# A change to a kernel

A Trainium2 kernel in Tile for eight cores. Each change is traced through the code before it is run; then its result is given, and at the end why.

## The inputs

From the reference program:

~~~python
kernel_name = 'mk_adj_preln_d2_adj_r2_f6cdd2'
_drawn_inputs = setup_float32
def setup_float32(seed: int=0):
    np.random.seed(seed)
    _w = jnp.asarray
    def _rec_inputs():
        import jax
        import jax.numpy as jnp
        _gk = jax.random.key(0)
        x = -0.000929 + 1 * jax.random.normal(jax.random.fold_in(_gk, 1), (8192, 128), jnp.float32)
        _a = jax.random.bernoulli(jax.random.fold_in(_gk, 2), 0.000976562, (8192, 8192))
        _a = jnp.logical_or(_a, jnp.eye(8192, dtype=bool))
        _af = _a.astype(jnp.float32)
        adj = _af
        return (x, adj)
    x, adj = _rec_inputs()
    def _L0_gnn_setup():
        import jax, jax.numpy as jnp
        import numpy as np
        N = 4096
        D = 128
        EPS = 1e-07
        NEG = -1000000000.0
        key = jax.random.key(0)
        kx, ka, kb = jax.random.split(key, 3)
        x = jax.random.normal(kx, (N, D), dtype=jnp.float32)
        adj = jax.random.randint(ka, (N, N), 0, 2).astype(jnp.float32)
        adj = adj.at[jnp.arange(N), jnp.arange(N)].set(1.0)
        beta = jax.random.uniform(kb, (1,), dtype=jnp.float32)
        return {'x': x, 'adj': adj, 'beta': beta}
    _L0_gnn_all = _L0_gnn_setup()
    _L0_gnn_in = {k: v for k, v in _L0_gnn_all.items() if k in ('beta',)}
    del _L0_gnn_all
    def _L1_gnn_setup():
        import jax, jax.numpy as jnp
        import numpy as np
        K = 2
        NEG = -9000000000000000.0
        N, C, CO = (3072, 128, 128)
        def _ln(x, g, b, eps=1e-05):
            m = x.mean(-1, keepdims=True)
            v = ((x - m) ** 2).mean(-1, keepdims=True)
            return (x - m) / jnp.sqrt(v + eps) * g + b
        key = jax.random.key(0)
        ks = jax.random.split(key, 6)
        x = jax.random.normal(ks[0], (N, C), jnp.float32)
        adj = (jax.random.uniform(ks[1], (N, N)) < 0.01).astype(jnp.float32)
        ff0_w = jax.random.normal(ks[2], (K, C, C), jnp.float32) / np.float32(np.sqrt(C))
        ff1_w = jax.random.normal(ks[3], (K, CO, C), jnp.float32) / np.float32(np.sqrt(C))
        attn_w = jax.random.normal(ks[4], (K, 2 * C), jnp.float32) / np.float32(np.sqrt(2 * C))
        return dict(x=x, adj=adj, ff0_w=ff0_w, ff1_w=ff1_w, attn_w=attn_w, g1=jnp.ones((C,), jnp.float32), b1=jnp.zeros((C,), jnp.float32), g2=jnp.ones((C,), jnp.float32), b2=jnp.zeros((C,), jnp.float32))
    _L1_gnn_all = _L1_gnn_setup()
    _L1_gnn_in = {k: v for k, v in _L1_gnn_all.items() if k in ('ff0_w', 'ff1_w', 'attn_w', 'g1', 'b1', 'g2', 'b2')}
    del _L1_gnn_all
    return {'x': x, 'adj': adj, 'L0_gnn_beta': _L0_gnn_in['beta'], 'L1_gnn_ff0_w': _L1_gnn_in['ff0_w'], 'L1_gnn_ff1_w': _L1_gnn_in['ff1_w'], 'L1_gnn_attn_w': _L1_gnn_in['attn_w'], 'L1_gnn_g1': _L1_gnn_in['g1'], 'L1_gnn_b1': _L1_gnn_in['b1'], 'L1_gnn_g2': _L1_gnn_in['g2'], 'L1_gnn_b2': _L1_gnn_in['b2']}
def setup_float32(seed=0):
    import zlib
    import numpy as np
    out = dict(_drawn_inputs(seed))
    spreads = {'L1_gnn_g1': (1.0, 0.2),
     'L1_gnn_b1': (0.0, 0.1),
     'L1_gnn_g2': (1.0, 0.2),
     'L1_gnn_b2': (0.0, 0.1)}
    factors = {}
    for name, (base, spread) in spreads.items():
        noise = np.random.default_rng([zlib.crc32(name.encode()), seed]).standard_normal(out[name].shape)
        drawn = base * np.exp(spread * noise) if base else spread * noise
        out[name] = jnp.asarray(drawn.astype(out[name].dtype))
    for name, factor in factors.items():
        out[name] = (out[name] * factor).astype(out[name].dtype)
    return out
def setup_inputs():
    return {k: jnp.asarray(v).astype(jnp.bfloat16) for k, v in setup_float32(0).items()}
~~~

## The kernel

This version passes the check below. Parts that the changes do not touch are left out, as marked.

~~~python
import numpy as np
import ml_dtypes
import concourse.bass as bass
import concourse.tile as tile
from concourse import mybir
from concourse.kernels.custom_comms.mesh import tile_mesh_allgather_device
BF = mybir.dt.bfloat16
F32 = mybir.dt.float32
I32 = mybir.dt.int32
A = mybir.AluOpType
AF = mybir.ActivationFunctionType
AX = mybir.AxisListType
PSUM = bass.MemoryType.PSUM
GROUPS = [list(range(8))]
N, D, T = 8192, 128, 8
# ... lines 16 to 34 left out
def load_consts(tc, nc, pool, tp, psum, ins, k):
# ... lines 36 to 43 left out
    pc = psum.tile([128, 512], F32, name="po")
    nc.tensor.matmul(out=pc[:, 0:8], lhsT=raw[:, :], rhs=k.ident[0:8, 0:8], start=True, stop=True)
    col = tp.tile([128, 8], BF, name="col")
    colf = tp.tile([128, 8], F32, name="colf")
    nc.vector.tensor_copy(out=col[:], in_=pc[:, 0:8])
    nc.vector.tensor_copy(out=colf[:], in_=pc[:, 0:8])
    ones = tp.tile([128, 128], BF, name="ones")
    nc.vector.memset(ones[:], 1.0)
    k.onerow = pool.tile([1, 128], BF, name="onerow")
    nc.vector.memset(k.onerow[:], 1.0)
# ... lines 54 to 60 stand in the diff
    for src, dst, cst, g, which in ((w0, k.w0g, k.c0, 4, 0), (w1, k.w1g, k.c1, 6, 1)):
        pw = psum.tile([128, 512], F32, name="po")
        for h in range(2):
            nc.tensor.matmul(out=pw[:, 128 * h:128 * h + 128], lhsT=src[:, h, :], rhs=k.ident, start=True, stop=True)
# ... lines 65 to 92 stand in the diff
    k.mine = pool.tile([128, T * W1S], BF, name="mine1")
# ... lines 94 to 104 stand in the diff
    for t in range(T):
        nc.vector.bn_aggr(out=mv[:, t, :], in_=st[:, t, :])
# ... lines 107 to 113 stand in the diff
    nc.scalar.activation(out=uu[:], in_=uu[:], func=AF.Ln)
    nc.scalar.activation(out=ri[:], in_=uu[:], func=AF.Exp, scale=-0.5)
    nc.vector.tensor_tensor(out=rs[:], in0=uu[:], in1=rs[:], op=A.subtract)
    nc.scalar.activation(out=k.n[:], in_=rs[:], func=AF.Exp, scale=0.5)
    nc.vector.tensor_copy(out=m3[:, :, 128], in_=k.n[:])
# ... lines 119 to 121 left out
def dense(tc, nc, ins, k, every1, own_out):
    adj = ins["adj"]
    pid = nc.partition_id()
    with tc.tile_pool(name="dp", bufs=1) as dp, tc.tile_pool(name="dq", bufs=1, space=PSUM) as dq:
# ... lines 126 to 128 left out
        sto = dp.tile([128, T * 4], F32, name="dst")
        mine2 = dp.tile([128, T * W2C], BF, name="dm2")
        e3 = every1[:].rearrange("p c (t w) -> p (c t) w", w=W1C)
# ... lines 132 to 136 left out
        hiT = dp.tile([128, 128], BF, name="dhiT")
# ... lines 138 to 145 left out
        x1 = dp.tile([128, 128], F32, name="dx")
        hb = dp.tile([128, 128], BF, name="dhb")
        xh = dp.tile([128, 128], BF, name="dxh")
        row = dp.tile([128, W2C], BF, name="drow")
        sf = dp.tile([128, 4], F32, name="dsf")
# ... lines 151 to 154 left out
        pE = dq.tile([128, 512], F32, name="dpE")
# ... lines 156 to 172 left out
        with tc.tile_pool(name="dv", bufs=1) as dv:
            V = dv.tile([128, 64, 128], BF, name="dV")
# ... lines 175 to 183 left out
            with tc.For_i(0, T, 1) as t:
# ... lines 185 to 208 left out
                nc.vector.tensor_scalar(out=tmp[:], in0=x1[:], scalar1=m, scalar2=r, op0=A.subtract, op1=A.mult)
                nc.vector.tensor_scalar(out=tmp[:], in0=tmp[:], scalar1=0.0, scalar2=None, op0=A.max)
                nc.vector.tensor_copy(out=h2o[:, bass.ds(t * 128, 128)], in_=tmp[:])
                m, r = ln_stats(nc, dp, tmp[:], "d2")
# ... lines 213 to 220 stand in the diff
                    nc.vector.tensor_tensor(out=row[:, 129 + 2 * h:130 + 2 * h], in0=sf[:, 2 * h + 1:2 * h + 2], in1=row[:, 128 + 2 * h:129 + 2 * h], op=A.subtract)
                nc.vector.tensor_copy(out=mine2[:, bass.ds(t * W2C, W2C)], in_=row[:])
        with tc.tile_pool(name="dw", bufs=1) as dw:
            every2 = dw.tile([128, 8, T * W2C], BF, name="dev2")
            tile_mesh_allgather_device(tc, every2[:], mine2[:], "R p f -> S p R f", replica_groups=GROUPS)
            f3 = every2[:].rearrange("p c (t w) -> p (c t) w", w=W2C)
            with tc.For_i(0, T, 1) as t:
# ... lines 228 to 233 left out
                for h in range(2):
                    for c in range(16):
# ... lines 236 to 242 left out
                        nc.vector.scalar_tensor_tensor(out=w[:], in0=w[:], scalar=0.01, in1=w[:], op0=A.mult, op1=A.max)
                        nc.vector.tensor_scalar(out=am[:], in0=Am[:, s], scalar1=0.0, scalar2=None, op0=A.is_gt)
                        nc.vector.tensor_scalar(out=am[:], in0=am[:], scalar1=9e15, scalar2=-9e15, op0=A.mult, op1=A.add)
                        nc.vector.tensor_tensor(out=S[:, s], in0=w[:], in1=am[:], op=A.add)
                    softmax_t(lambda b, et: nc.tensor.matmul(out=pV[:, 0:128], lhsT=et, rhs=f3[:, b, 0:128], start=b == 0, stop=b == 63))
# ... lines 248 to 254 stand in the diff
                    nc.vector.tensor_scalar(out=hb[:], in0=tmp[:], scalar1=m, scalar2=r, op0=A.subtract, op1=A.mult)
                    nc.tensor.matmul(out=pE[:, 0:128], lhsT=hb[:], rhs=k.ident, start=True, stop=True)
                    nc.vector.tensor_copy(out=xh[:], in_=pE[:, 0:128])
                    nc.tensor.matmul(out=pE[:, 0:128], lhsT=xh[:], rhs=k.w1g[:, h, :], start=True, stop=True)
                    nc.vector.tensor_tensor(out=tmp[:], in0=pE[:, 0:128], in1=k.c1[:, h, :], op=A.add)
                    nc.vector.tensor_scalar(out=w[:, 0:128], in0=tmp[:], scalar1=0.0, scalar2=None, op0=A.min)
                    nc.scalar.activation(out=w[:, 0:128], in_=w[:, 0:128], func=AF.Exp)
                    nc.vector.scalar_tensor_tensor(out=tmp[:], in0=tmp[:], scalar=0.0, in1=w[:, 0:128], op0=A.max, op1=A.add)
                    nc.vector.tensor_scalar(out=tmp[:], in0=tmp[:], scalar1=-1.0, scalar2=0.5, op0=A.add, op1=A.mult)
                    nc.vector.tensor_tensor(out=x1[:], in0=x1[:], in1=tmp[:], op=A.add)
# ... lines 265 to 271 stand in the diff
U16 = mybir.dt.int16
def sparse_consts(tc, nc, pool, tp, t1, ins, k):
    k.beta = pool.tile([128, 1], F32, name="beta")
    bb = tp.tile([128, 1], BF, name="betab")
    nc.sync.dma_start(out=bb[:], in_=ins["L0_gnn_beta"][:].unsqueeze(0).to_broadcast([128, 1]))
# ... lines 277 to 292 left out
    k.ident = k.cat[:, 273:401]
# ... lines 294 to 316 left out
def gather(nc, t, k, out, g, rhs):
    for z in range(2):
        for hf in range(2):
            m = 2 * g + hf
            nc.tensor.matmul(out=out[64 * hf:64 * hf + 64, :], lhsT=selcols(t, k, m, z), rhs=rhs(2 * m + z), start=z == 0, stop=z == 1, tile_position=(0, 64 * hf), skip_group_check=True)
def own_pairs(tc, nc, tp, psum, k):
    for c in range(2):
        pa = psum.tile([128, 512], F32, name="po")
        for q in range(4):
            nc.tensor.matmul(out=pa[:, 128 * q:128 * q + 128], lhsT=k.hiT[:, 4 * c + q, :], rhs=k.hiTb[:, 4 * c + q, :], start=True, stop=True)
        nc.scalar.activation(out=k.Eown[:, 4 * c:4 * c + 4, :], in_=pa[:].rearrange("p (t i) -> p t i", t=4), func=AF.Exp)
        pd = psum.tile([128, 512], F32, name="po")
        for q in range(4):
            nc.tensor.matmul(out=pd[:, 128 * q:128 * q + 128], lhsT=k.adg[:, 4 * c + q, :], rhs=k.dsc, start=True, stop=True)
        mo = k.M[:, 4 * c:4 * c + 4, 16, :]
        nc.vector.tensor_copy(out=mo, in_=pd[:].rearrange("p (t i) -> p t i", t=4))
# ... lines 333 to 339 stand in the diff
            a.append(aq.tile([128, 1024], BF, name="aq"))
            o = 2048 * qd + 1024 * e
            nc.sync.dma_start(out=a[e][:], in_=adj[t * 128:t * 128 + 128, o:o + 1024])
        p = pw.tile([128, 512], F32, name="pw")
# ... lines 344 to 349 stand in the diff
    pp = pw.tile([128, 512], F32, name="pw")
    nc.tensor.matmul(out=pp[:, 0:64], lhsT=k.tri, rhs=af, start=True, stop=True)
    posm = fp.tile([128, 64], BF, name="posm")
    nc.vector.tensor_tensor(out=posm[:], in0=pp[:, 0:64], in1=af, op=A.mult)
    px = k.pxp.tile([128, 64, 40], BF, name="px")
# ... lines 355 to 360 stand in the diff
    gw = fp.tile([128, 16, 16], U16, name="gw")
# ... lines 362 to 368 stand in the diff
    GT = k.gtp.tile([128, 2048], BF, name="GT")
    E = bp.tile([128, 16, 128], BF, name="E")
    ns = bp.tile([128, 16], F32, name="ns")
    for g0, ng in PIECES:
        pv = pb.tile([128, 512], F32, name="pb")
        for g in range(g0, g0 + ng):
# ... lines 375 to 384 stand in the diff
            nc.tensor.matmul(out=pg[:, 128 * q:128 * q + 128], lhsT=V[:, 4 * pc + q, 0:128], rhs=k.ident, start=True, stop=True)
        if pc == 3:
# ... lines 387 to 392 stand in the diff
            g = 4 * pc + q
            nc.tensor.matmul(out=pS[:, 128 * q:128 * q + 128], lhsT=GT[:, 128 * g:128 * g + 128], rhs=k.hiTb[:, t, :], start=True, stop=True)
        nc.scalar.activation(out=E[:, 4 * pc:4 * pc + 4, :], in_=pS[:].rearrange("p (g i) -> p g i", i=128), func=AF.Exp)
# ... lines 396 to 401 stand in the diff
        nc.tensor.matmul(out=po[:, 0:129], lhsT=E[:, g, :], rhs=Vn[:, g, :], start=False, stop=g == 15)
    rd = bp.tile([128, 1], F32, name="rd")
    nc.vector.tensor_copy(out=k.den0[:, t:t + 1], in_=po[:, 128:129])
    nc.vector.reciprocal(out=rd[:], in_=po[:, 128:129])
# ... lines 406 to 408 left out
    mv = bp.tile([128, 2], F32, name="mv")
    mv2 = bp.tile([128, 2], F32, name="mv2")
    l1 = bp.tile([128, 4], F32, name="l1")
    u = bp.tile([128, 128], BF, name="u")
    nc.vector.bn_stats(out=st[:], in_=x1)
# ... lines 414 to 419 stand in the diff
    nc.scalar.activation(out=l1[:, 2:3], in_=l1[:, 0:1], func=AF.Exp, scale=-1.0)
    nc.scalar.activation(out=l1[:, 1:2], in_=l1[:, 0:1], func=AF.Exp, scale=-0.5)
    uT = bp.tile([128, 128], BF, name="uT")
# ... lines 423 to 473 stand in the diff
    st = bp.tile([128, 2, 6], F32, name="st")
    rs = bp.tile([128, 2], F32, name="rs")
# ... lines 476 to 487 stand in the diff
    nc.scalar.activation(out=rs[:], in_=mv[:, :, 1], func=AF.Ln, bias=k.eps[:])
    nc.scalar.activation(out=rs[:], in_=rs[:], func=AF.Exp, scale=-0.5)
    for h in range(2):
        nc.vector.tensor_scalar(out=z[:, h, :], in0=att[:, h, :], scalar1=mv[:, h, 0:1], scalar2=rs[:, h:h + 1], op0=A.subtract, op1=A.mult)
        nc.tensor.matmul(out=pz[:, 128 * h:128 * h + 128], lhsT=z[:, h, :], rhs=k.ident, start=True, stop=True)
# ... lines 493 to 502 left out
    nc.gpsimd.tensor_tensor(out=y[:, 0, :], in0=e[:, 0, :], in1=e[:, 1, :], op=A.add)
    nc.vector.tensor_scalar(out=y[:, 0, :], in0=y[:, 0, :], scalar1=0.5, scalar2=-1.0, op0=A.mult, op1=A.add)
    nc.vector.tensor_tensor(out=k.send[t // 2][:, (t % 2) * 128:(t % 2) * 128 + 128], in0=y[:, 0, :], in1=k.x1[:, t, :], op=A.add)
def flags(tc, nc, k, pool, psum):
# ... lines 507 to 513 stand in the diff
    nc.tensor.matmul(out=pc[:], lhsT=ones[:], rhs=k.act[:].rearrange("p t b -> p (t b)"), start=True, stop=True)
    cnt = pool.tile([128, T, 64], BF, name="fcnt")
    nc.vector.tensor_copy(out=cnt[:], in_=pc[:].rearrange("p (t b) -> p t b", t=T))
# ... lines 517 to 528 left out
def kernel(tc, ins, outs):
# ... lines 530 to 533 left out
    with tc.tile_pool(name="per", bufs=1) as pool:
# ... lines 535 to 540 left out
        with tc.tile_pool(name="mid", bufs=1) as mid:
            k.sel = mid.tile([128, T * 32 * SR + 24], BF, name="sel")
            k.M = mid.tile([128, T, NG, 128], U16, name="M")
# ... lines 544 to 554 stand in the diff
                k.hiT = t1.tile([128, T, 128], BF, name="hiT")
                k.Eown = t1.tile([128, T, 128], BF, name="Eown")
                k.hiTb = t1.tile([128, T, 128], BF, name="hiTb")
                k.hown = t1.tile([128, T, 129], BF, name="hown")
                k.adg = t1.tile([128, T, 128], BF, name="adg")
                every1 = t1.tile([128, 8, T * W1S], BF, name="every1")
                nc.vector.memset(k.sel[:, 0:T * 32 * SR].rearrange("p (q r) -> p q r", r=SR)[:, :, 0:24], 0.0)
                nc.vector.memset(k.sel[:, T * 32 * SR:T * 32 * SR + 24], 0.0)
# ... lines 563 to 568 stand in the diff
                nc.sync.dma_start(out=k.x[:, 0:4, :], in_=xr[:, 0:4, :])
                nc.sync.dma_start(out=k.x[:, 4:8, :], in_=xr[:, 4:8, :])
                sparse_consts(tc, nc, pool, tp, t1, ins, k)
                for t in range(T):
# ... lines 573 to 602 stand in the diff
                k.rb = t2.tile([128, T, 2, 128], BF, name="rb")
                tile_mesh_allgather_device(tc, every2[:], k.mine2[:].rearrange("p t w -> p (t w)"), "R p f -> S p R f", replica_groups=GROUPS)
                f3 = every2[:].rearrange("p c (t w) -> p (c t) w", w=W2S)
                for t in range(T):
                    rows_r(tc, nc, k, t, pzp)
                with tc.tile_pool(name="flp", bufs=1) as flp:
# ... lines 609 to 611 left out
                with tc.tile_pool(name="ev", bufs=2) as ev:
# ... lines 613 to 623 left out
        with tc.tile_pool(name="pfl", bufs=1, space=PSUM) as pf:
# ... lines 625 to 628 left out
        with tc.If(fl > 0):
            with tc.tile_pool(name="fb", bufs=1) as fb:
# ... lines 631 to 634 left out
            with tc.tile_pool(name="fo", bufs=1) as fo:
# ... lines 636 to 639 left out
~~~

## The check

Each version is built for the chip and then run in the instruction-level simulator with its race detector on. The run must end, and the outputs must be finite and agree with the reference within bounds. A version can fail by a data race, a semaphore race, a deadlock, NaN or inf, wrong values, a read of memory that it has not written, or a refusal by the build. The simulator fills memory that was never written with NaN and refuses most reads of bytes that still belong to an earlier tile. Tile gives a tile its slot at its first write; tiles of one tag take their slots in the order in which the code first writes them, while other ready work may be reordered; a deadlock over slots is found when the kernel is built.

## Change 1, to the kernel above

~~~diff
--- before.py
+++ after.py
@@ -54,7 +54,7 @@
     bb1 = tp.tile([128, 2, 128], BF, name="bb1")
     nc.vector.tensor_scalar(out=bb1[:, 0, :], in0=ones[:], scalar1=colf[:, 5:6], scalar2=None, op0=A.mult)
     nc.vector.tensor_scalar(out=bb1[:, 1, :], in0=ones[:], scalar1=colf[:, 7:8], scalar2=None, op0=A.mult)
-    k.w0g = pool.tile([128, 2, 128], BF, name="w0g")
+    k.w0g = pool.tile([128, 2, 129], BF, name="w0g")
     k.w1g = pool.tile([128, 2, 128], BF, name="w1g")
     k.c0 = pool.tile([128, 2, 128], F32, name="c0")
     k.c1 = pool.tile([128, 2, 128], F32, name="c1")
@@ -65,28 +65,33 @@
         pw2 = pw[:, 0:256].rearrange("p (h c) -> p h c", h=2)
         wt = tp.tile([128, 2, 128], BF, name="wt%d" % which)
         nc.vector.tensor_copy(out=wt[:], in_=pw2)
-        nc.vector.tensor_scalar(out=dst[:], in0=pw2, scalar1=colf[:, g:g + 1], scalar2=None, op0=A.mult)
+        nc.vector.tensor_scalar(out=dst[:, :, 0:128], in0=pw2, scalar1=colf[:, g:g + 1], scalar2=None, op0=A.mult)
         pb = psum.tile([128, 512], F32, name="po")
         nc.tensor.matmul(out=pb[:, 0:256], lhsT=bb1[:, which, :], rhs=wt[:].rearrange("p h c -> p (h c)"), start=True, stop=True)
         nc.vector.tensor_copy(out=cst[:], in_=pb[:, 0:256].rearrange("p (h c) -> p h c", h=2))
     pv = psum.tile([128, 512], F32, name="po")
     for h in range(2):
         nc.tensor.matmul(out=pv[:, 2 * h:2 * h + 2], lhsT=w0[:, h, :], rhs=col[:, 2 * h:2 * h + 2], start=True, stop=True)
-    vraw = tp.tile([128, 4], BF, name="vraw")
-    k.v = pool.tile([128, 4], BF, name="v")
-    nc.vector.tensor_copy(out=vraw[:], in_=pv[:, 0:4])
-    nc.vector.tensor_scalar(out=k.v[:], in0=pv[:, 0:4], scalar1=colf[:, 4:5], scalar2=None, op0=A.mult)
+    vraw = tp.tile([128, 5], BF, name="vraw")
+    k.v = pool.tile([128, 5], BF, name="v")
+    vf = tp.tile([128, 5], F32, name="vf")
+    nc.vector.tensor_copy(out=vf[:, 0:4], in_=pv[:, 0:4])
+    nc.vector.tensor_tensor(out=vf[:, 4:5], in0=vf[:, 3:4], in1=vf[:, 1:2], op=A.subtract)
+    nc.vector.tensor_copy(out=vraw[:], in_=vf[:])
+    nc.vector.tensor_scalar(out=k.v[:], in0=vf[:], scalar1=colf[:, 4:5], scalar2=None, op0=A.mult)
     inv = tp.tile([128, 128], BF, name="inv")
     nc.vector.memset(inv[:], 1.0 / 128)
     pq = psum.tile([128, 512], F32, name="po")
-    nc.tensor.matmul(out=pq[:, 0:256], lhsT=inv[:], rhs=k.w0g[:].rearrange("p h c -> p (h c)"), start=True, stop=True)
-    nc.tensor.matmul(out=pq[:, 256:260], lhsT=inv[:], rhs=k.v[:], start=True, stop=True)
-    nc.vector.tensor_tensor(out=k.w0g[:], in0=k.w0g[:], in1=pq[:, 0:256].rearrange("p (h c) -> p h c", h=2), op=A.subtract)
-    nc.vector.tensor_tensor(out=k.v[:], in0=k.v[:], in1=pq[:, 256:260], op=A.subtract)
+    nc.tensor.matmul(out=pq[:, 0:256], lhsT=k.ident[:, 127:128].to_broadcast([128, 128]), rhs=k.w0g[:, :, 0:128], start=True, stop=True)
+    nc.tensor.matmul(out=pq[:, 256:261], lhsT=inv[:], rhs=k.v[:], start=True, stop=True)
+    nc.vector.tensor_tensor(out=k.w0g[:, :, 0:128], in0=k.w0g[:, :, 0:128], in1=pq[:, 0:256].rearrange("p (h c) -> p h c", h=2), op=A.subtract)
+    nc.vector.tensor_tensor(out=k.v[:], in0=k.v[:], in1=pq[:, 256:261], op=A.subtract)
+    for h in range(2):
+        nc.vector.tensor_copy(out=k.w0g[:, h, 128:129], in_=k.ident[:, 127:128])
     ps = psum.tile([128, 512], F32, name="po")
-    nc.tensor.matmul(out=ps[:, 0:4], lhsT=bb1[:, 0, :], rhs=vraw[:], start=True, stop=True)
-    k.vb = pool.tile([128, 4], F32, name="vb")
-    nc.vector.tensor_copy(out=k.vb[:], in_=ps[:, 0:4])
+    nc.tensor.matmul(out=ps[:, 0:5], lhsT=bb1[:, 0, :], rhs=vraw[:], start=True, stop=True)
+    k.vb = pool.tile([128, 5], F32, name="vb")
+    nc.vector.tensor_copy(out=k.vb[:], in_=ps[:, 0:5])
     k.c1row = pool.tile([1, 2, 128], BF, name="c1row")
     nc.vector.tensor_copy(out=k.c1row[:], in_=k.c1[0:1, :, :])
 def stage_a(tc, nc, pool, tp, ins, k):
@@ -94,11 +99,10 @@
     m3 = k.mine[:].rearrange("p (t w) -> p t w", t=T)
     st = tp.tile([128, T, 6], F32, name="ast")
     mv = tp.tile([128, T, 2], F32, name="amv")
-    sq = tp.tile([128, T, 128], BF, name="asq")
     rs = tp.tile([128, T], F32, name="ars")
     uu = tp.tile([128, T], F32, name="auu")
     ri = tp.tile([128, T], F32, name="ari")
-    u = tp.tile([128, T, 128], BF, name="au")
+    u = k.hown[:, :, 0:128]
     k.n = pool.tile([128, T], F32, name="nrm")
     for t in range(T):
         nc.vector.bn_stats(out=st[:, t, :], in_=k.x[:, t, :])
@@ -107,7 +111,7 @@
     for t in range(T):
         nc.vector.tensor_scalar(out=u[:, t, :], in0=k.x[:, t, :], scalar1=mv[:, t, 0:1], scalar2=0.0, op0=A.subtract, op1=A.max)
     for t in range(T):
-        nc.scalar.activation(out=sq[:, t, :], in_=u[:, t, :], func=AF.Square, accum_out=uu[:, t:t + 1])
+        nc.scalar.activation(out=m3[:, t, 0:128], in_=u[:, t, :], func=AF.Square, accum_out=uu[:, t:t + 1])
     nc.vector.tensor_scalar(out=rs[:], in0=mv[:, :, 1], scalar1=1e-5, scalar2=None, op0=A.add)
     nc.vector.tensor_scalar(out=uu[:], in0=uu[:], scalar1=1e-30, scalar2=None, op0=A.max)
     nc.scalar.activation(out=rs[:], in_=rs[:], func=AF.Ln)
@@ -213,8 +217,8 @@
                 nc.vector.tensor_scalar(out=row[:, 0:128], in0=tmp[:], scalar1=m, scalar2=r, op0=A.subtract, op1=A.mult)
                 nc.tensor.matmul(out=pE[:, 0:128], lhsT=row[:, 0:128], rhs=k.ident, start=True, stop=True)
                 nc.vector.tensor_copy(out=hb[:], in_=pE[:, 0:128])
-                nc.tensor.matmul(out=pE[:, 0:4], lhsT=hb[:], rhs=k.v[:], start=True, stop=True)
-                nc.vector.tensor_tensor(out=sf[:], in0=pE[:, 0:4], in1=k.vb[:], op=A.add)
+                nc.tensor.matmul(out=pE[:, 0:4], lhsT=hb[:], rhs=k.v[:, 0:4], start=True, stop=True)
+                nc.vector.tensor_tensor(out=sf[:], in0=pE[:, 0:4], in1=k.vb[:, 0:4], op=A.add)
                 nc.vector.tensor_copy(out=sto[:, bass.ds(t * 4, 4)], in_=sf[:])
                 for h in range(2):
                     nc.vector.tensor_copy(out=row[:, 128 + 2 * h:129 + 2 * h], in_=sf[:, 2 * h + 1:2 * h + 2])
@@ -248,7 +252,7 @@
                     nc.vector.tensor_scalar(out=hb[:], in0=pV[:, 0:128], scalar1=den[:], scalar2=None, op0=A.mult)
                     nc.tensor.matmul(out=pE[:, 0:128], lhsT=hb[:], rhs=k.ident, start=True, stop=True)
                     nc.vector.tensor_copy(out=xh[:], in_=pE[:, 0:128])
-                    nc.tensor.matmul(out=pE[:, 0:128], lhsT=xh[:], rhs=k.w0g[:, h, :], start=True, stop=True)
+                    nc.tensor.matmul(out=pE[:, 0:128], lhsT=xh[:], rhs=k.w0g[:, h, 0:128], start=True, stop=True)
                     nc.vector.tensor_tensor(out=tmp[:], in0=pE[:, 0:128], in1=k.c0[:, h, :], op=A.add)
                     nc.vector.tensor_tensor(out=tmp[:], in0=tmp[:], in1=hi[:], op=A.add)
                     m, r = ln_stats(nc, dp, tmp[:], "d3")
@@ -265,7 +269,7 @@
                 nc.vector.tensor_copy(out=own_out[:, bass.ds(t * 128, 128)], in_=x1[:])
 AQ = 6
 W1S = W1C
-W2S = 260
+W2S = 132
 WIN = 40
 SR = 104
 NG = 17
@@ -333,7 +337,7 @@
         nc.vector.tensor_tensor(out=k.Eown[:, 4 * c:4 * c + 4, :], in0=k.Eown[:, 4 * c:4 * c + 4, :], in1=mo, op=A.mult)
         nc.vector.tensor_tensor(out=mo, in0=mo, in1=k.eyem.unsqueeze(1).to_broadcast([128, 4, 128]), op=A.max)
 def front(tc, nc, t, k, fp, aq, pw, pf, adj):
-    wsb = fp.tile([128, 64, 17], BF, name="wsb")
+    wsb = k.wp.tile([128, 64, 17], BF, name="wsb")
     for qd in range(4):
         a = []
         for e in range(2):
@@ -344,6 +348,7 @@
         for b in range(16):
             nc.tensor.matmul(out=p[:, 17 * b:17 * b + 17], lhsT=a[b // 8][:, 128 * (b % 8):128 * (b % 8) + 128], rhs=k.packed, start=True, stop=True)
         nc.scalar.activation(out=wsb[:, 16 * qd:16 * qd + 16, :], in_=p[:, 0:272].rearrange("p (b w) -> p b w", w=17), func=AF.Copy)
+        yield
     af = k.act[:, t, :]
     nc.vector.scalar_tensor_tensor(out=af.rearrange("p (z m) -> p z m", z=2), in0=wsb[:, :, 16].rearrange("p (m z) -> p z m", z=2), scalar=0.0,
                                    in1=k.notown[:, t, :].rearrange("p (z m) -> p z m", z=2), op0=A.is_gt, op1=A.mult)
@@ -355,6 +360,7 @@
     nc.gpsimd.tensor_copy(out=px[:].rearrange("p (m z) s -> p z m s", z=2), in_=posm[:].rearrange("p (z m) -> p z m", z=2).unsqueeze(3).to_broadcast([128, 2, 32, 40]))
     sel = k.sel[:, t * 32 * SR:(t + 1) * 32 * SR].rearrange("p (m r) -> p m r", r=SR)[:, :, 24:104]
     nc.vector.tensor_tensor(out=sel, in0=px[:].rearrange("p (m z) s -> p m (z s)", z=2), in1=k.iota.unsqueeze(1).to_broadcast([128, 32, 80]), op=A.is_equal)
+    yield
     pg = pf.tile([128, 512], F32, name="pf")
     for g in range(16):
         gather(nc, t, k, pg[:, 16 * g:16 * g + 16], g, lambda b: wsb[:, b, 0:16])
@@ -362,7 +368,12 @@
     nc.vector.tensor_copy(out=gw[:], in_=pg[:, 0:256].rearrange("p (g w) -> p g w", w=16))
     nc.vector.tensor_tensor(out=k.M[:, t, 0:16, :].rearrange("p g (k w) -> p g k w", w=16), in0=gw[:].unsqueeze(2).to_broadcast([128, 16, 8, 16]),
                             in1=k.bitm.unsqueeze(1).to_broadcast([128, 16, 8, 16]), op=A.bitwise_and)
+    yield
 PIECES = ((0, 3), (3, 3), (6, 3), (9, 3), (12, 2), (14, 2))
+def scale_values(nc, V, Vn, ns, c):
+    gs = slice(8 * c, 8 * c + 8)
+    nc.gpsimd.tensor_tensor(out=ns[:, gs], in0=V[:, gs, 128], in1=V[:, gs, 129], op=A.add)
+    nc.gpsimd.tensor_tensor(out=Vn[:, gs, 0:128], in0=V[:, gs, 0:128], in1=ns[:, gs].unsqueeze(2).to_broadcast([128, 8, 128]), op=A.mult)
 def layer0(tc, nc, t, k, bp, pb, pm, e3):
     V = bp.tile([128, 16, W1S], BF, name="V")
     Vn = k.Vn[t % 2]
@@ -375,10 +386,11 @@
             o = W1S * (g - g0)
             gather(nc, t, k, pv[:, o:o + W1S], g, lambda b: e3[:, b, :])
         nc.scalar.activation(out=V[:, g0:g0 + ng, :], in_=pv[:, 0:W1S * ng].rearrange("p (g d) -> p g d", d=W1S), func=AF.Copy)
-    for c in range(2):
-        gs = slice(8 * c, 8 * c + 8)
-        nc.gpsimd.tensor_tensor(out=ns[:, gs], in0=V[:, gs, 128], in1=V[:, gs, 129], op=A.add)
-        nc.gpsimd.tensor_tensor(out=Vn[:, gs, 0:128], in0=V[:, gs, 0:128], in1=ns[:, gs].unsqueeze(2).to_broadcast([128, 8, 128]), op=A.mult)
+        if g0 == 12:
+            scale_values(nc, V, Vn, ns, 0)
+        elif g0 == 14:
+            scale_values(nc, V, Vn, ns, 1)
+        yield
     for pc in range(4):
         pg = pb.tile([128, 512], F32, name="pb")
         for q in range(4):
@@ -387,6 +399,7 @@
             nc.vector.tensor_copy(out=GT[:, 512 * pc:512 * pc + 512], in_=pg[:])
         else:
             nc.scalar.activation(out=GT[:, 512 * pc:512 * pc + 512], in_=pg[:], func=AF.Copy)
+        yield
     for pc in range(4):
         pS = pb.tile([128, 512], F32, name="pb")
         for q in range(4):
@@ -396,6 +409,7 @@
         if pc % 2:
             gs = slice(4 * pc - 4, 4 * pc + 4)
             nc.vector.tensor_tensor(out=E[:, gs, :], in0=E[:, gs, :], in1=k.M[:, t, gs, :], op=A.mult)
+        yield
     po = pm.tile([128, 512], F32, name="po")
     nc.tensor.matmul(out=po[:, 0:129], lhsT=k.Eown[:, t, :], rhs=k.hown[:, t, :], start=True, stop=False)
     for g in range(16):
@@ -414,6 +428,7 @@
     nc.vector.bn_aggr(out=mv[:], in_=st[:])
     nc.vector.tensor_scalar(out=u[:], in0=x1, scalar1=mv[:, 0:1], scalar2=0.0, op0=A.subtract, op1=A.max)
     nc.scalar.activation(out=l1[:, 0:1], in_=mv[:, 1:2], func=AF.Ln, bias=k.eps[:])
+    yield
     nc.tensor.matmul(out=po[:, 129:257], lhsT=u[:], rhs=k.ident, start=True, stop=True)
     nc.vector.bn_stats(out=st[:], in_=u[:])
     nc.vector.bn_aggr(out=mv2[:], in_=st[:])
@@ -423,51 +438,47 @@
     nc.scalar.activation(out=uT[:], in_=po[:, 129:257], func=AF.Copy)
     nc.scalar.activation(out=l1[:, 3:4], in_=mv2[:, 1:2], func=AF.Ln, bias=k.eps[:], scale=l1[:, 2:3])
     nc.scalar.activation(out=l1[:, 3:4], in_=l1[:, 3:4], func=AF.Exp, scale=-0.5)
-    nc.tensor.matmul(out=po[:, 257:261], lhsT=uT[:], rhs=k.v[:], start=True, stop=True)
-    nc.tensor.matmul(out=po[:, 0:256], lhsT=uT[:], rhs=k.w0g[:].rearrange("p h c -> p (h c)"), start=True, stop=True)
+    yield
+    nc.tensor.matmul(out=po[:, 257:262], lhsT=uT[:], rhs=k.v[:], start=True, stop=True)
     nc.vector.tensor_tensor(out=l1[:, 3:4], in0=l1[:, 3:4], in1=l1[:, 1:2], op=A.mult)
     row = k.mine2[:, t, :]
     s4 = k.s4[:, t, :]
-    nc.vector.scalar_tensor_tensor(out=s4, in0=po[:, 257:261], scalar=l1[:, 3:4], in1=k.vb[:], op0=A.mult, op1=A.add)
-    tz = s4.rearrange("p (h z) -> p z h", z=2)
+    nc.vector.scalar_tensor_tensor(out=s4, in0=po[:, 257:262], scalar=l1[:, 3:4], in1=k.vb[:], op0=A.mult, op1=A.add)
+    tz = s4[:, 0:4].rearrange("p (h z) -> p z h", z=2)
     dx = bp.tile([128, 2], F32, name="dx")
-    nc.scalar.activation(out=dx[:], in_=tz[:, 1, :], func=AF.Exp, scale=0.01)
-    nc.scalar.activation(out=row[:, 258:260], in_=tz[:, 1, :], func=AF.Exp, scale=0.99)
-    nc.scalar.activation(out=row[:, 256:258], in_=tz[:, 1, :], func=AF.Exp, scale=0.01)
+    nc.scalar.activation(out=dx[:], in_=s4[:, 1:5:3], func=AF.Exp, scale=0.01)
+    nc.scalar.activation(out=row[:, 128:130], in_=tz[:, 1, :], func=AF.Exp, scale=0.99)
     nc.scalar.activation(out=k.rcol[:, t, :], in_=tz[:, 0, :], func=AF.Exp, scale=-0.99)
-    for h in range(2):
-        nc.vector.tensor_scalar(out=row[:, 128 * h:128 * h + 128], in0=po[:, 128 * h:128 * h + 128], scalar1=l1[:, 3:4], scalar2=dx[:, h:h + 1], op0=A.mult, op1=A.mult)
+    nc.vector.tensor_copy(out=row[:, 127:131:3], in_=dx[:])
+    nc.vector.tensor_tensor(out=l1[:, 3:4], in0=l1[:, 3:4], in1=dx[:, 0:1], op=A.mult)
+    nc.vector.tensor_scalar(out=row[:, 0:127], in0=u[:, 0:127], scalar1=mv2[:, 0:1], scalar2=l1[:, 3:4], op0=A.subtract, op1=A.mult)
     nc.gpsimd.tensor_scalar(out=k.h2[:, t, :], in0=u[:], scalar1=l1[:, 1:2], scalar2=None, op0=A.mult)
+    yield
 def rows_r(tc, nc, k, t, pm):
     pr = pm.tile([128, 512], F32, name="pz")
     for h in range(2):
         nc.tensor.matmul(out=pr[:, 128 * h:128 * h + 128], lhsT=k.rcol[:, t, h:h + 1].to_broadcast([128, 128]), rhs=k.ident, start=True, stop=True)
     nc.scalar.activation(out=k.rb[:, t, :, :], in_=pr[:, 0:256].rearrange("p (h i) -> p h i", h=2), func=AF.Copy)
 def layer1(tc, nc, t, k, bp, pb, pm, pzp, f3):
-    V = bp.tile([128, NG, 2, 129], BF, name="V12")
-    dq = bp.tile([128, NG, 4], BF, name="dq")
-    nc.gpsimd.tensor_copy(out=dq[:, 16, :], in_=k.mine2[:, t, 256:260])
-    pd = pm.tile([128, 512], F32, name="pd")
-    for g in range(16):
-        gather(nc, t, k, pd[:, 4 * g:4 * g + 4], g, lambda b: f3[:, b, 256:260])
-    nc.vector.tensor_copy(out=dq[:, 0:16, :], in_=pd[:, 0:64].rearrange("p (g w) -> p g w", w=4))
-    nc.gpsimd.tensor_copy(out=V[:, 16, :, 0:128], in_=k.mine2[:, t, 0:256].rearrange("p (h c) -> p h c", h=2))
-    nc.gpsimd.tensor_copy(out=V[:, :, :, 128], in_=dq[:, :, 0:2])
+    V = bp.tile([128, NG, W2S], BF, name="V2")
+    for g0, ng in PIECES:
+        pv = pb.tile([128, 512], F32, name="pb")
+        for g in range(g0, g0 + ng):
+            o = 131 * (g - g0)
+            gather(nc, t, k, pv[:, o:o + 131], g, lambda b: f3[:, b, 0:131])
+        nc.scalar.activation(out=V[:, g0:g0 + ng, 0:131], in_=pv[:, 0:131 * ng].rearrange("p (g d) -> p g d", d=131), func=AF.Copy)
+    nc.gpsimd.tensor_copy(out=V[:, 16, :], in_=k.mine2[:, t, :])
     hc = bp.tile([128, 2, 128], BF, name="hc")
+    qe = [bp.tile([128, NG, 128], BF, name="qe%d" % h) for h in range(2)]
+    W = bp.tile([128, NG, 2, 128], BF, name="W")
+    M1 = bp.tile([128, NG, 128], BF, name="M1")
+    nc.scalar.activation(out=qe[0][:], in_=V[:, :, 128:129].to_broadcast([128, NG, 128]), func=AF.Copy)
+    nc.gpsimd.tensor_copy(out=qe[1][:], in_=V[:, :, 129:130].to_broadcast([128, NG, 128]))
+    nc.gpsimd.tensor_tensor(out=M1[:], in0=k.M[:, t, :, :], in1=V[:, :, 130:131].to_broadcast([128, NG, 128]), op=A.mult)
     nc.gpsimd.tensor_tensor(out=hc[:], in0=k.h2[:, t, :].unsqueeze(1).to_broadcast([128, 2, 128]), in1=k.c0[:], op=A.add)
-    for pc in range(8):
-        pv = pb.tile([128, 512], F32, name="pb")
-        for q in range(2):
-            gather(nc, t, k, pv[:, 256 * q:256 * q + 256], 2 * pc + q, lambda b: f3[:, b, 0:256])
-        nc.scalar.activation(out=V[:, 2 * pc:2 * pc + 2, :, 0:128], in_=pv[:].rearrange("p (g h c) -> p g h c", g=2, h=2), func=AF.Copy)
-    W = []
-    for h in range(2):
-        qe = bp.tile([128, NG, 128], BF, name="qe")
-        nc.gpsimd.tensor_copy(out=qe[:], in_=dq[:, :, 2 + h:3 + h].to_broadcast([128, NG, 128]))
-        w = bp.tile([128, NG, 128], BF, name="W%d" % h)
-        nc.vector.tensor_tensor(out=w[:], in0=qe[:], in1=k.rb[:, t, h, :].unsqueeze(1).to_broadcast([128, NG, 128]), op=A.max)
-        nc.vector.tensor_tensor(out=w[:], in0=w[:], in1=k.M[:, t, :, :], op=A.mult)
-        W.append(w)
+    for h in range(2):
+        nc.vector.tensor_tensor(out=qe[h][:], in0=qe[h][:], in1=k.rb[:, t, h, :].unsqueeze(1).to_broadcast([128, NG, 128]), op=A.max)
+        nc.vector.tensor_tensor(out=W[:, :, h, :], in0=qe[h][:], in1=k.M[:, t, :, :] if h == 0 else M1[:], op=A.mult)
     att = bp.tile([128, 2, 128], F32, name="att")
     mv = bp.tile([128, 2, 2], F32, name="mv")
     rd = bp.tile([128, 2], F32, name="rd")
@@ -476,12 +487,17 @@
     z = bp.tile([128, 2, 128], BF, name="z")
     zT = bp.tile([128, 2, 128], BF, name="zT")
     po = pm.tile([128, 512], F32, name="po")
+    py = pm.tile([128, 512], F32, name="pd")
     pz = pzp.tile([128, 512], F32, name="pz")
-    for h in range(2):
-        for g in range(NG):
-            nc.tensor.matmul(out=po[:, 129 * h:129 * h + 129], lhsT=W[h][:, g, :], rhs=V[:, g, h, :], start=g == 0, stop=g == NG - 1)
-        nc.vector.reciprocal(out=rd[:, h:h + 1], in_=po[:, 129 * h + 128:129 * h + 129])
-        nc.vector.scalar_tensor_tensor(out=att[:, h, :], in0=po[:, 129 * h:129 * h + 128], scalar=rd[:, h:h + 1], in1=hc[:, h, :], op0=A.mult, op1=A.add)
+    oT = bp.tile([128, 2, 128], BF, name="oT")
+    for g in range(NG):
+        nc.tensor.matmul(out=po[:, 0:256], lhsT=V[:, g, 0:128], rhs=W[:, g, :, :].rearrange("p h i -> p (h i)"), start=g == 0, stop=g == NG - 1)
+    nc.scalar.activation(out=oT[:], in_=po[:, 0:256].rearrange("p (h i) -> p h i", h=2), func=AF.Copy)
+    for h in range(2):
+        nc.tensor.matmul(out=py[:, 129 * h:129 * h + 129], lhsT=oT[:, h, :], rhs=k.w0g[:, h, :], start=True, stop=True)
+    nc.vector.reciprocal(out=rd[:], in_=py[:, 128:258:129])
+    for h in range(2):
+        nc.vector.scalar_tensor_tensor(out=att[:, h, :], in0=py[:, 129 * h:129 * h + 128], scalar=rd[:, h:h + 1], in1=hc[:, h, :], op0=A.mult, op1=A.add)
     for h in range(2):
         nc.vector.bn_stats(out=st[:, h, :], in_=att[:, h, :])
         nc.vector.bn_aggr(out=mv[:, h, :], in_=st[:, h, :])
@@ -507,7 +523,7 @@
     mx = pool.tile([128, 8], F32, name="fmx")
     f1 = pool.tile([128, 8], F32, name="ff")
     pr = pool.tile([128, T, 32], F32, name="fpair")
-    ng = pool.tile([128, T * 4], F32, name="fneg")
+    ng = pool.tile([128, T * 5], F32, name="fneg")
     ones = pool.tile([128, 128], BF, name="fones")
     nc.vector.memset(ones[:], 1.0)
     pc = psum.tile([128, 512], F32, name="pz")
@@ -544,11 +560,11 @@
             k.act = mid.tile([128, T, 64], BF, name="act")
             k.x1 = mid.tile([128, T, 128], F32, name="x1")
             k.h2 = mid.tile([128, T, 128], BF, name="h2")
-            k.s4 = mid.tile([128, T, 4], F32, name="s4")
+            k.s4 = mid.tile([128, T, 5], F32, name="s4")
             k.den0 = mid.tile([128, T], F32, name="den0")
             k.rcol = mid.tile([128, T, 2], BF, name="rcol")
             k.mine2 = mid.tile([128, T, W2S], BF, name="mine2")
-            with tc.tile_pool(name="t1", bufs=1) as t1, tc.tile_pool(name="fp", bufs=2) as fp, \
+            with tc.tile_pool(name="t1", bufs=1) as t1, tc.tile_pool(name="fp", bufs=2) as fp, tc.tile_pool(name="wp", bufs=3) as k.wp, \
                     tc.tile_pool(name="aq", bufs=AQ) as aq, tc.tile_pool(name="pxp", bufs=1) as k.pxp, tc.tile_pool(name="tp", bufs=1) as tp, \
                     tc.tile_pool(name="pw", bufs=2, space=PSUM) as pw, tc.tile_pool(name="pf", bufs=1, space=PSUM) as pf, \
                     tc.tile_pool(name="pm", bufs=2, space=PSUM) as pm:
@@ -563,6 +579,7 @@
                 k.Vn = [t1.tile([128, 16, 129], BF, name="Vn%d" % i) for i in range(2)]
                 for v in k.Vn:
                     nc.vector.memset(v[:, :, 128:129], 1.0)
+                nc.gpsimd.memset(k.mine2[:, :, 131:132], 0.0)
                 k.pid = nc.partition_id()
                 k.x = pool.tile([128, T, 128], BF, name="x")
                 xr = ins["x"][:, :].rearrange("(t p) d -> p t d", p=128)
@@ -573,30 +590,50 @@
                     nc.gpsimd.dma_start(out=k.adg[:, t, :], in_=ins["adj"][t * 128:t * 128 + 128, bass.ds(k.pid * 1024 + t * 128, 128)])
                 stage_a(tc, nc, pool, tp, ins, k)
                 tile_mesh_allgather_device(tc, every1[:], k.mine[:], "R p f -> S p R f", replica_groups=GROUPS)
-                m3 = k.mine[:].rearrange("p (t w) -> p t w", t=T)
-                for c in range(2):
-                    pt = pm.tile([128, 512], F32, name="po")
-                    for q in range(4):
-                        nc.tensor.matmul(out=pt[:, 128 * q:128 * q + 128], lhsT=m3[:, 4 * c + q, 0:128], rhs=k.ident, start=True, stop=True)
-                    p4 = pt[:].rearrange("p (t i) -> p t i", t=4)
-                    nc.vector.tensor_copy(out=k.hiT[:, 4 * c:4 * c + 4, :], in_=p4)
-                    nc.scalar.activation(out=k.hiTb[:, 4 * c:4 * c + 4, :], in_=p4, func=AF.Copy, scale=k.beta[:])
-                front(tc, nc, 0, k, fp, aq, pw, pf, ins["adj"])
-                own_pairs(tc, nc, tp, pm, k)
-                nc.gpsimd.memset(k.hown[:, :, 128:129], 1.0)
-                for t in range(T):
-                    nc.scalar.activation(out=k.hown[:, t, 0:128], in_=m3[:, t, 0:128], func=AF.Copy, scale=k.n[:, t:t + 1])
-                front(tc, nc, 1, k, fp, aq, pw, pf, ins["adj"])
-                load_consts(tc, nc, pool, tp, pm, ins, k)
-                e3 = every1[:].rearrange("p c (t w) -> p (c t) w", w=W1S)
-                AHEAD = 3
-                for t in range(2, AHEAD):
-                    front(tc, nc, t, k, fp, aq, pw, pf, ins["adj"])
-                with tc.tile_pool(name="bp", bufs=2) as bp, tc.tile_pool(name="gtp", bufs=2) as k.gtp, tc.tile_pool(name="pb", bufs=3, space=PSUM) as pb:
+                with tc.tile_pool(name="bp", bufs=2) as bp, tc.tile_pool(name="gtp", bufs=2) as k.gtp, tc.tile_pool(name="pb", bufs=3, space=PSUM) as pb, \
+                        tc.manual_schedule(engines={mybir.EngineType.PE}):
+                    e3 = every1[:].rearrange("p c (t w) -> p (c t) w", w=W1S)
+                    F = [front(tc, nc, t, k, fp, aq, pw, pf, ins["adj"]) for t in range(T)]
+                    L = [layer0(tc, nc, t, k, bp, pb, pm, e3) for t in range(T)]
+                    def run(gens, t, n=1):
+                        if 0 <= t < T:
+                            for _ in range(n):
+                                next(gens[t])
+                    m3 = k.mine[:].rearrange("p (t w) -> p t w", t=T)
+                    run(F, 0, 5)
+                    for c in range(2):
+                        pt = pm.tile([128, 512], F32, name="po")
+                        for q in range(4):
+                            nc.tensor.matmul(out=pt[:, 128 * q:128 * q + 128], lhsT=m3[:, 4 * c + q, 0:128], rhs=k.ident, start=True, stop=True)
+                        p4 = pt[:].rearrange("p (t i) -> p t i", t=4)
+                        nc.vector.tensor_copy(out=k.hiT[:, 4 * c:4 * c + 4, :], in_=p4)
+                        nc.scalar.activation(out=k.hiTb[:, 4 * c:4 * c + 4, :], in_=p4, func=AF.Copy, scale=k.beta[:])
+                    run(F, 1, 3)
+                    own_pairs(tc, nc, tp, pm, k)
+                    nc.gpsimd.memset(k.hown[:, :, 128:129], 1.0)
                     for t in range(T):
-                        layer0(tc, nc, t, k, bp, pb, pm, e3)
-                        if t + AHEAD < T:
-                            front(tc, nc, t + AHEAD, k, fp, aq, pw, pf, ins["adj"])
+                        nc.scalar.activation(out=k.hown[:, t, 0:128], in_=m3[:, t, 0:128], func=AF.Copy, scale=k.n[:, t:t + 1])
+                    load_consts(tc, nc, pool, tp, pm, ins, k)
+                    for t in range(-1, T):
+                        run(L, t + 1, 6)
+                        run(F, t + 1, 1)
+                        run(L, t, 1)
+                        if t < 0:
+                            run(L, 0, 8)
+                            run(F, 1, 2)
+                            run(F, 2, 5)
+                            continue
+                        for q in range(4):
+                            run(L, t + 1, 1)
+                            if q % 2:
+                                run(F, t + 3, 1)
+                        run(L, t, 1)
+                        for q in range(4):
+                            run(L, t + 1, 1)
+                            if q % 2:
+                                run(F, t + 3, 1)
+                        run(L, t, 1)
+                        run(F, t + 3, 1)
             with tc.tile_pool(name="t2", bufs=1) as t2, tc.tile_pool(name="cp", bufs=2) as bp, \
                     tc.tile_pool(name="pm2", bufs=1, space=PSUM) as pm, tc.tile_pool(name="pz2", bufs=2, space=PSUM) as pzp, tc.tile_pool(name="pb2", bufs=4, space=PSUM) as pb:
                 every2 = t2.tile([128, 8, T * W2S], BF, name="every2")
~~~

### Trace

1. Hunks in order.
- `load_consts`: `k.w0g` becomes [128, 2, 129]; the weight scaling writes columns 0:128 of it. `vraw`, `k.v` and `k.vb` grow to 5 columns and `vf` is new. The subtracted row now comes from a broadcast of `k.ident[:, 127:128]`, and column 128 receives that column.
- `stage_a`: `u` is a view of `k.hown`; the Square output goes to `m3`; `sq` is dropped.
- `dense`: slices `0:4` and `0:128`.
- `W2S` goes from 260 to 132.
- `front` and `layer0` become generators; `wsb` moves to `k.wp` (3 slots); `scale_values` is split out.
- `layer0` tail: the `k.w0g` product is removed, and `row` has a new layout.
- `layer1`: tiles `V2`, `qe0`, `qe1`, `W`, `M1`, `oT`; PSUM tag "pd" now holds `py`.
- `flags`, `k.s4`: 5 columns. `kernel`: a memset of `mine2` column 131, and a driver under `tc.manual_schedule` for PE.

2. Does the new subtraction keep the algebra? With `lhsT` equal to e127 in every column, `pq[m, c] = w0g[127, c]`, so row 127 is subtracted from all rows and row 127 itself becomes exactly 0. A shift common to all rows of W is harmless only if the left vector sums to zero. In `layer0` the values are now `(u - mv2[0]) * l1[3]` for channels 0..126, and the missing z127 equals minus their sum. So sum over c<127 of z_c(W_c - W_127) equals the full product. The channel slot 127 is free because its weight row is zero, and `k.w0g[:, h, 128:129] = ident[:, 127]` routes that slot to output column 128. `dense` feeds rows normalised with `m, r`, which are centred, so it agrees too, up to rounding.

3. Operand shapes: `rhs=k.w0g[:, :, 0:128]` is [128, 2, 128] with head step 129, while `out=pq[:, 0:256]` is flat. Both name 256 elements in the same order and the output is half a bank. The Trainium skill (SBUF page) gives an operand one start and step/count pairs per dimension, so a two-level free pattern can be encoded. Whether the builder compares ranks is not printed; this stays a small risk. The step-0 stationary already has a like operand in `rows_r`.

4. Five score columns: `vf[4] = vf[3] - vf[1]`, the destination score of head 1 minus that of head 0, in order s0, d0, s1, d1. `pq[:, 256:261]` is a separate start in the same bank; nothing accumulates there, so clearing bits loses nothing. `vf[:, 0:4]` is filled before `vf[3]` is read, and all five columns before `vraw` and `k.v`.

5. `stage_a`: who writes `k.hown` before the read? The subtract/max writes `u[:, t, :]` for every t first. `k.hown` is created before the call. `m3[:, t, 0:128]` takes the squares and is to be overwritten by the values afterwards; lines 119 to 121 are left out. Later `k.hown[:, t, 0:128] = m3 * n` replaces `u`, and Tile orders it after the reads of `u`. The accumulator output `uu` stays fp32.

6. Generator counts. `front` yields 4 + 1 + 1 = 6 times. F0: 5, then 1 at t=-1. F1: 3, then 2 at t=-1, then 1 at t=0. F2: 5 at t=-1, then 1 at t=1. F3: at t=0 two in the first q loop, two in the second, one at the end, 5 in all; the sixth at t=2. F7 starts at t=4 and ends at t=6. None is advanced past 6.

7. `layer0` yields 6 + 4 + 4 + 1 + 1 + 1 = 17. L0: 6 and 8 at t=-1, then three singles at t=0. L1 at t=0: 6, 4, 4 = 14, and its three singles at t=1. L7 ends at t=7 with 17; index 8 is skipped by `0 <= t < T`. So every `row`, `k.s4` and `k.h2` is written before the second gather.

8. Does L(t) read something its front has not written? L1's gathers at t=0 need `k.sel` for tile 1, written in F1's fifth step at t=-1. `k.M` for tile 1 comes in F1's sixth step, `run(F, t + 1, 1)`, before L1's mask products. For L7, F7 reaches step 5 at the end of t=4 and step 6 at t=6, when L7 starts its pieces. The order holds.

9. Slots with PE pinned. `wsb`: F2 and F3 are alive during t=0, F1 having ended; two of three. `V`, `E`, `GT`: L(t) and L(t+1) overlap, two slots, and L(t+2) begins only after L(t) ends. `Vn[t % 2]` follows the same pattern. `px` and `pg` live within one step. `po` in pm has 2 slots and only L(t) holds one. `pb` tiles end within their steps. PSUM is 2+1+2+3 = 8 banks. Program order itself never needs a slot freed by a later instruction, so a cycle would need a tag written out of order, which the check's description excludes.

10. `row` layout: `s4[:, 1:5:3]` names 1 and 4, so dx0 = exp(0.01 d0) and the ratio exp(0.01(d1-d0)). `row[:, 127:131:3]` names 127 and 130; 128:130 hold exp(0.99 d); 0:127 the values; 131 is the memset. All 132 are written before the allgather sends them. Is `l1[3]` multiplied by dx0 too early for `s4`? The `s4` instruction stands before the multiply, and the in-place write depends on that read. `po[:, 257:262]` is inside 512.

11. `layer1`: pieces are 3*131 = 393 columns, inside a bank. `V[:, 0:16, 131]` stays unwritten, but the reads are 0:128, 128, 129 and 130; closed. The softmax weight factors into exp(0.01 d) * max(exp(0.99 d), exp(-0.99 s)). Head 0 gets dx0 from V; head 1 gets dx0 times the ratio in `M1`, which is exp(0.01 d1). Correct. The product is [c, (h i)], 256 columns, one accumulation chain over 17 groups in one bank, uninterrupted. `oT[:, h, :]` times [128, 129] lands in `py` 0:129 and 129:258; `py[:, 128:258:129]` names 128 and 257, the two denominators. These round once to bf16 in `oT`, well under a percent.

12. `M1` on GpSimd multiplies int16 by bf16 in SBUF, no PSUM operand. The Vector product before it also mixed int16 and bf16; the Trainium skill (GPSIMD page) says the ordinary elementwise path computes in fp32. Power-of-two mask values keep the scaling exact, and a column's scale cancels in the ratio. `qe[0]` by ScalarE reads a step-0 pattern, which is only a step.

13. Space: per layer1 buffer -4284 -136 +4352 +4352 +512 = +4796, twice about 9.6 KB; `every2` gives back 16384 and `mine2` 2048. In the first phase wsb adds 2176 and `asq` and `au` give back 4096. PSUM in phase two is 2+2+4 = 8 banks.

14. `flags`: `ng` at T*5 matches `k.s4` at 5 columns; lines 517 to 528 are left out.

15. No fault was found. The riskiest new access is the shared channel 127 carrying the denominator, closed by the zeroed row 127 together with `k.w0g[:, h, 128:129]`. What remains is builder acceptance of the split `rhs`, the stepped slices and the PE-only manual schedule. The forecast is a pass.

Verdict before the run: it passes the check (chance of passing: 80 in 100).

### Result

The version passed the check.

## Why change 1 passed

A near version read memory that it had not written, or went out of bounds:

~~~text
concourse.bass_interp.WorkerFailure: Worker process crashed during simulation: 2 (exit code 1), 3 (exit code 1), 4 (exit code 1), 6 (exit code 1), 7 (exit code 1), 8 (exit code 1)
Worker 2 raised RuntimeError: Attempt to read data for sbuf tensor mine2_118 (id: 22) accessed memory that's partially uninitialized
(The other workers' errors are in this exception's `raised`, and on stderr.)
~~~

From that version to this one (the hunks that bear on the fault; 14 others are left out):

~~~diff
--- before.py
+++ after.py
@@ -568,4 +580,5 @@
                 for v in k.Vn:
                     nc.vector.memset(v[:, :, 128:129], 1.0)
+                nc.gpsimd.memset(k.mine2[:, :, 131:132], 0.0)
                 k.pid = nc.partition_id()
                 k.x = pool.tile([128, T, 128], BF, name="x")
~~~

The new row layout could most easily have broken at its padding column. `W2S = 132`, but the tail of `layer0` fills only columns 0 to 130: `row[:, 0:127]`, `row[:, 127:131:3]` (127 and 130) and `row[:, 128:130]`. The allgather sends all of it, `k.mine2[:].rearrange("p t w -> p (t w)")`, and `layer1` copies `k.mine2[:, t, :]` whole. Column 131 of every tile is therefore read.

The line that keeps this right is `nc.gpsimd.memset(k.mine2[:, :, 131:132], 0.0)`, which runs before any of those reads. The near version lacks that memset, and the hunk given as bearing on the fault changes neither `W2S` nor the row writes. Its message says that a read of `mine2_118` "accessed memory that's partially uninitialized". It does not name the instruction; the allgather is the likely one, since it is the first reader.

The deciding rule is the checker's, stated in the check: a version can fail by a read of memory that it has not written. The kernel before the change needed no memset: `W2S = 260` and its writes covered 0:256, 256:258 and 258:260.

On the receiving side only `f3[:, b, 0:131]` is gathered, and no printed line reads column 131 of `V`. The zero therefore changes no printed result; it only makes the read legal. The 14 other hunks are not printed; in the code shown, no other line writes column 131 of `k.mine2`.

On a chip. No chip run of this version is shown, and a pass in the simulator leaves that open.

The trace in hindsight. The forecast was right. Step 10 decided it: it lists 0:127, 127 and 130, 128:130 and "131 is the memset", and then says "All 132 are written before the allgather sends them". Step 11 closed the matching gap in `V`. Step 15 named channel 127 as the riskiest access instead, although that was also sound. Step 5 rested on left-out lines 119 to 121 for the overwrite of `m3`, step 12 on the unprinted mask constants, and step 14 on lines 517 to 528. The pass settles the build's acceptance of the split `rhs`, the stepped slices and the PE-only manual schedule, which steps 3 and 15 left open.

To carry over. When a row is repacked and its width is padded, list the columns that are written and compare them with every whole-row read, a collective's send included. A padding column that no arithmetic uses still needs a write before a whole-row read like the allgather's send or the copy in `layer1` here.
